# Simplified count expressions and loop bodies in the dense-layer phase and the GAT score phase

A Trainium2 kernel in raw Bass, reviewed for correctness before it was run.

## The reference

~~~python
import numpy as np
import jax
import jax.numpy as jnp
def _softmax(x, axis=-1):
    return jax.nn.softmax(x, axis=axis)
def _gelu(x):
    return jax.nn.gelu(x, approximate=True)
def _silu(x):
    return jax.nn.silu(x)
def _sigmoid(x):
    return jax.nn.sigmoid(x)
def _layernorm(x, axis=-1, eps=1e-05):
    m = jnp.mean(x, axis=axis, keepdims=True)
    v = jnp.var(x, axis=axis, keepdims=True)
    return (x - m) / jnp.sqrt(v + eps)
def _scatter_add(tgt, idx, src, axis=0):
    return tgt.at[idx].add(src)
def _segment_sum(src, seg, n):
    return jax.ops.segment_sum(src, seg, n)
kernel_name = 'mk_gnn_preln_d4_gnn_r16_cf5529'
def setup_inputs(seed: int=0):
    np.random.seed(seed)
    _w = jnp.asarray
    def _rec_inputs():
        import jax
        import jax.numpy as jnp
        _gk = jax.random.key(seed)
        x = -0.0003713 + 1 * jax.random.normal(jax.random.fold_in(_gk, 1), (3125, 256), jnp.float32)
        src = jax.random.randint(jax.random.fold_in(_gk, 2), (100000,), 0, 3125, jnp.int32)
        dst = jax.random.randint(jax.random.fold_in(_gk, 3), (100000,), 0, 3125, jnp.int32)
        _o = jnp.argsort(dst, stable=True)
        src = src[_o]
        dst = dst[_o]
        edge_attr_64 = 0.000283511 + 1.00007 * jax.random.normal(jax.random.fold_in(_gk, 12), (100000, 64), jnp.float32)
        edge_weight = jax.random.uniform(jax.random.fold_in(_gk, 14), (100000,), jnp.float32, 0.0, 1)
        return (x, src, dst, edge_attr_64, edge_weight)
    x, src, dst, edge_attr_64, edge_weight = _rec_inputs()
    def _L0_gnn_setup():
        import jax, jax.numpy as jnp
        import numpy as np
        N, E = (3125, 50000)
        NFEAT, NHID, NCLASS, HEADS = (256, 256, 64, 4)
        NEG_SLOPE = 0.2
        def gat_conv(x, src, dst, W, a_src, a_dst, b):
            H, C = a_src.shape
            h = (x @ W).reshape(-1, H, C)
            alpha_s = jnp.einsum('nhc,hc->nh', h, a_src)
            alpha_d = jnp.einsum('nhc,hc->nh', h, a_dst)
            e = jax.nn.leaky_relu(alpha_s[src] + alpha_d[dst], NEG_SLOPE)
            m = jax.ops.segment_max(e, dst, num_segments=N)
            ex = jnp.exp(e - m[dst])
            s = jax.ops.segment_sum(ex, dst, num_segments=N)
            alpha = ex / (s[dst] + 1e-16)
            out = jax.ops.segment_sum(h[src] * alpha[:, :, None], dst, num_segments=N)
            return out.reshape(-1, H * C) + b
        key = jax.random.key(seed)
        ks = jax.random.split(key, 12)
        glorot = lambda k, shape: jax.random.normal(k, shape, jnp.float32) * jnp.sqrt(2.0 / (shape[0] + shape[-1]))
        x = jax.random.normal(ks[0], (N, NFEAT), jnp.float32)
        edge_index = jax.random.randint(ks[1], (2, E), 0, N, jnp.int64)
        W1 = glorot(ks[2], (NFEAT, HEADS * NCLASS))
        att_src1 = glorot(ks[3], (HEADS, NCLASS))
        att_dst1 = glorot(ks[4], (HEADS, NCLASS))
        b1 = jnp.zeros((HEADS * NCLASS,), jnp.float32)
        W2 = glorot(ks[5], (NHID, HEADS * NCLASS))
        att_src2 = glorot(ks[6], (HEADS, NCLASS))
        att_dst2 = glorot(ks[7], (HEADS, NCLASS))
        b2 = jnp.zeros((HEADS * NCLASS,), jnp.float32)
        return {'x': x, 'edge_index': edge_index, 'W1': W1, 'att_src1': att_src1, 'att_dst1': att_dst1, 'b1': b1, 'W2': W2, 'att_src2': att_src2, 'att_dst2': att_dst2, 'b2': b2}
    _L0_gnn_all = _L0_gnn_setup()
    _L0_gnn_in = {k: v for k, v in _L0_gnn_all.items() if k in ('W1', 'att_src1', 'att_dst1', 'b1', 'W2', 'att_src2', 'att_dst2', 'b2')}
    del _L0_gnn_all
    def _L1_gnn_setup():
        import jax, jax.numpy as jnp
        import numpy as np
        N_NODES = 3125
        N_EDGES = 50000
        DIM = 256
        HEADS = 8
        DIM_OUT = 32
        key = jax.random.key(seed)
        ks = jax.random.split(key, 9)
        s = 1.0 / np.sqrt(DIM)
        inner = HEADS * DIM_OUT
        return {'x': jax.random.normal(ks[0], (N_NODES, DIM), dtype=jnp.float32), 'Wq': jax.random.uniform(ks[1], (DIM, inner), jnp.float32, -s, s), 'bq': jax.random.uniform(ks[2], (inner,), jnp.float32, -s, s), 'Wk': jax.random.uniform(ks[3], (DIM, inner), jnp.float32, -s, s), 'bk': jax.random.uniform(ks[4], (inner,), jnp.float32, -s, s), 'Wv': jax.random.uniform(ks[5], (DIM, inner), jnp.float32, -s, s), 'bv': jax.random.uniform(ks[6], (inner,), jnp.float32, -s, s), 'src': jax.random.randint(ks[7], (N_EDGES,), 0, N_NODES), 'dst': jax.random.randint(ks[8], (N_EDGES,), 0, N_NODES)}
    _L1_gnn_all = _L1_gnn_setup()
    _L1_gnn_in = {k: v for k, v in _L1_gnn_all.items() if k in ('Wq', 'bq', 'Wk', 'bk', 'Wv', 'bv')}
    del _L1_gnn_all
    def _L2_gnn_setup():
        import jax, jax.numpy as jnp
        import numpy as np
        N_NODES = 25000
        N_EDGES = 18750
        D_NODE = 256
        D_EDGE = 64
        LN_EPS = 0.001
        key = jax.random.key(seed)
        k1, k2, k3, k4 = jax.random.split(key, 4)
        node_features = jax.random.normal(k1, (N_NODES, D_NODE), dtype=jnp.float32)
        edge_index = jax.random.randint(k2, (2, N_EDGES), 0, N_NODES, dtype=jnp.int32)
        edge_features = jax.random.normal(k3, (N_EDGES, D_EDGE), dtype=jnp.float32)
        W = jax.random.normal(k4, (D_NODE + D_EDGE, D_NODE), dtype=jnp.float32) * (1.0 / np.sqrt(D_NODE + D_EDGE))
        b = jnp.zeros((D_NODE,), dtype=jnp.float32)
        gamma = jnp.ones((D_NODE,), dtype=jnp.float32)
        beta = jnp.zeros((D_NODE,), dtype=jnp.float32)
        return {'node_features': node_features, 'edge_index': edge_index, 'edge_features': edge_features, 'W': W, 'b': b, 'gamma': gamma, 'beta': beta}
    _L2_gnn_all = _L2_gnn_setup()
    _L2_gnn_in = {k: v for k, v in _L2_gnn_all.items() if k in ('W', 'b', 'gamma', 'beta')}
    del _L2_gnn_all
    def _L3_gnn_setup():
        import jax, jax.numpy as jnp
        import numpy as np
        N_NODES = 3125
        N_EDGES = 50000
        F_IN = 256
        F_OUT = 64
        HEADS = 4
        LEAKY_ALPHA = 0.2
        key = jax.random.key(seed)
        ks = jax.random.split(key, 8)
        x = jax.random.normal(ks[0], (N_NODES, F_IN), dtype=jnp.float32)
        W = jax.random.normal(ks[1], (HEADS, F_IN, F_OUT), dtype=jnp.float32) * 0.05
        a_self = jax.random.normal(ks[2], (HEADS, F_OUT), dtype=jnp.float32) * 0.05
        a_neigh = jax.random.normal(ks[3], (HEADS, F_OUT), dtype=jnp.float32) * 0.05
        bias = jnp.zeros((HEADS, F_OUT), dtype=jnp.float32)
        adj_val = jnp.ones((N_EDGES,), dtype=jnp.float32)
        edge_row = jax.random.randint(ks[4], (N_EDGES,), 0, N_NODES, dtype=jnp.int32)
        edge_col = jax.random.randint(ks[5], (N_EDGES,), 0, N_NODES, dtype=jnp.int32)
        return {'x': x, 'W': W, 'a_self': a_self, 'a_neigh': a_neigh, 'bias': bias, 'adj_val': adj_val, 'edge_row': edge_row, 'edge_col': edge_col}
    _L3_gnn_all = _L3_gnn_setup()
    _L3_gnn_in = {k: v for k, v in _L3_gnn_all.items() if k in ('W', 'a_self', 'a_neigh', 'bias')}
    del _L3_gnn_all
    return {'x': x, 'src': src, 'dst': dst, 'edge_attr_64': edge_attr_64, 'edge_weight': edge_weight, 'L0_gnn_W1': _L0_gnn_in['W1'], 'L0_gnn_att_src1': _L0_gnn_in['att_src1'], 'L0_gnn_att_dst1': _L0_gnn_in['att_dst1'], 'L0_gnn_b1': _L0_gnn_in['b1'], 'L0_gnn_W2': _L0_gnn_in['W2'], 'L0_gnn_att_src2': _L0_gnn_in['att_src2'], 'L0_gnn_att_dst2': _L0_gnn_in['att_dst2'], 'L0_gnn_b2': _L0_gnn_in['b2'], 'L1_gnn_Wq': _L1_gnn_in['Wq'], 'L1_gnn_bq': _L1_gnn_in['bq'], 'L1_gnn_Wk': _L1_gnn_in['Wk'], 'L1_gnn_bk': _L1_gnn_in['bk'], 'L1_gnn_Wv': _L1_gnn_in['Wv'], 'L1_gnn_bv': _L1_gnn_in['bv'], 'L2_gnn_W': _L2_gnn_in['W'], 'L2_gnn_b': _L2_gnn_in['b'], 'L2_gnn_gamma': _L2_gnn_in['gamma'], 'L2_gnn_beta': _L2_gnn_in['beta'], 'L3_gnn_W': _L3_gnn_in['W'], 'L3_gnn_a_self': _L3_gnn_in['a_self'], 'L3_gnn_a_neigh': _L3_gnn_in['a_neigh'], 'L3_gnn_bias': _L3_gnn_in['bias']}
def reference(x, src, dst, edge_attr_64, edge_weight, L0_gnn_W1, L0_gnn_att_src1, L0_gnn_att_dst1, L0_gnn_b1, L0_gnn_W2, L0_gnn_att_src2, L0_gnn_att_dst2, L0_gnn_b2, L1_gnn_Wq, L1_gnn_bq, L1_gnn_Wk, L1_gnn_bk, L1_gnn_Wv, L1_gnn_bv, L2_gnn_W, L2_gnn_b, L2_gnn_gamma, L2_gnn_beta, L3_gnn_W, L3_gnn_a_self, L3_gnn_a_neigh, L3_gnn_bias):
    import jax
    import jax.numpy as jnp
    def _L0_gnn_ref(x, edge_index, W1, att_src1, att_dst1, b1, W2, att_src2, att_dst2, b2):
        import jax, jax.numpy as jnp
        import numpy as np
        N, E = (3125, 50000)
        NFEAT, NHID, NCLASS, HEADS = (256, 256, 64, 4)
        NEG_SLOPE = 0.2
        def gat_conv(x, src, dst, W, a_src, a_dst, b):
            H, C = a_src.shape
            h = (x @ W).reshape(-1, H, C)
            alpha_s = jnp.einsum('nhc,hc->nh', h, a_src)
            alpha_d = jnp.einsum('nhc,hc->nh', h, a_dst)
            e = jax.nn.leaky_relu(alpha_s[src] + alpha_d[dst], NEG_SLOPE)
            m = jax.ops.segment_max(e, dst, num_segments=N)
            ex = jnp.exp(e - m[dst])
            s = jax.ops.segment_sum(ex, dst, num_segments=N)
            alpha = ex / (s[dst] + 1e-16)
            out = jax.ops.segment_sum(h[src] * alpha[:, :, None], dst, num_segments=N)
            return out.reshape(-1, H * C) + b
        loops = jnp.arange(N, dtype=edge_index.dtype)
        src = jnp.concatenate([edge_index[0], loops])
        dst = jnp.concatenate([edge_index[1], loops])
        x0 = jax.nn.relu(gat_conv(x, src, dst, W1, att_src1, att_dst1, b1))
        x2 = gat_conv(x0, src, dst, W2, att_src2, att_dst2, b2)
        return x2
    def _L1_gnn_ref(x, Wq, bq, Wk, bk, Wv, bv, src, dst):
        import jax, jax.numpy as jnp
        import numpy as np
        N_NODES = 3125
        N_EDGES = 50000
        DIM = 256
        HEADS = 8
        DIM_OUT = 32
        n = x.shape[0]
        q = (x @ Wq + bq).reshape(n, HEADS, DIM_OUT)
        k = (x @ Wk + bk).reshape(n, HEADS, DIM_OUT)
        v = (x @ Wv + bv).reshape(n, HEADS, DIM_OUT)
        scores = jnp.einsum('ehd,ehd->eh', q[src], k[dst]) / jnp.sqrt(jnp.asarray(DIM_OUT, dtype=x.dtype))
        m = jax.ops.segment_max(scores, dst, num_segments=n)
        m = jnp.where(jnp.isfinite(m), m, 0.0)
        e = jnp.exp(scores - m[dst])
        z = jax.ops.segment_sum(e, dst, num_segments=n)
        p = e / jnp.maximum(z[dst], 1e-16)
        out = jax.ops.segment_sum(v[src] * p[:, :, None], dst, num_segments=n)
        return out.reshape(n, HEADS * DIM_OUT)
    def _L2_gnn_ref(node_features, edge_index, edge_features, W, b, gamma, beta):
        import jax, jax.numpy as jnp
        import numpy as np
        N_NODES = 25000
        N_EDGES = 18750
        D_NODE = 256
        D_EDGE = 64
        LN_EPS = 0.001
        source = edge_index[0]
        target = edge_index[1]
        msgs = jnp.concatenate([node_features[source], edge_features], axis=-1)
        msgs = jax.nn.silu(msgs @ W + b)
        out = jax.ops.segment_sum(msgs, target, num_segments=node_features.shape[0])
        mean = jnp.mean(out, axis=-1, keepdims=True)
        var = jnp.mean(jnp.square(out - mean), axis=-1, keepdims=True)
        out = (out - mean) * jax.lax.rsqrt(var + LN_EPS) * gamma + beta
        return out
    def _L3_gnn_ref(x, W, a_self, a_neigh, bias, adj_val, edge_row, edge_col):
        import jax, jax.numpy as jnp
        import numpy as np
        N_NODES = 3125
        N_EDGES = 50000
        F_IN = 256
        F_OUT = 64
        HEADS = 4
        LEAKY_ALPHA = 0.2
        N = x.shape[0]
        feats = jnp.einsum('nf,hfo->hno', x, W)
        s_self = jnp.einsum('hno,ho->hn', feats, a_self)
        s_neigh = jnp.einsum('hno,ho->hn', feats, a_neigh)
        z = s_self[:, edge_row] + s_neigh[:, edge_col]
        e = jnp.where(z > 0, z, LEAKY_ALPHA * z) * adj_val[None, :]
        def seg_softmax(e_h):
            m = jax.ops.segment_max(e_h, edge_row, num_segments=N)
            ex = jnp.exp(e_h - m[edge_row])
            s = jax.ops.segment_sum(ex, edge_row, num_segments=N)
            return ex / s[edge_row]
        alpha = jax.vmap(seg_softmax)(e)
        def aggregate(alpha_h, feat_h):
            return jax.ops.segment_sum(alpha_h[:, None] * feat_h[edge_col], edge_row, num_segments=N)
        out = jax.vmap(aggregate)(alpha, feats) + bias[:, None, :]
        out = jnp.transpose(out, (1, 0, 2)).reshape(N, -1)
        return jax.nn.relu(out)
    edge_index = jnp.stack([src, dst])
    h = jnp.maximum(_layernorm(x, axis=-1), 0.0)
    x = x + _L0_gnn_ref(h, edge_index, L0_gnn_W1, L0_gnn_att_src1, L0_gnn_att_dst1, L0_gnn_b1, L0_gnn_W2, L0_gnn_att_src2, L0_gnn_att_dst2, L0_gnn_b2)
    h = jnp.maximum(_layernorm(x, axis=-1), 0.0)
    x = x + _L1_gnn_ref(h, L1_gnn_Wq, L1_gnn_bq, L1_gnn_Wk, L1_gnn_bk, L1_gnn_Wv, L1_gnn_bv, src, dst)
    h = jnp.maximum(_layernorm(x, axis=-1), 0.0)
    x = x + _L2_gnn_ref(h, edge_index, edge_attr_64, L2_gnn_W, L2_gnn_b, L2_gnn_gamma, L2_gnn_beta)
    h = jnp.maximum(_layernorm(x, axis=-1), 0.0)
    x = x + _L3_gnn_ref(h, L3_gnn_W, L3_gnn_a_self, L3_gnn_a_neigh, L3_gnn_bias, edge_weight, src, dst)
    return x
_drawn_inputs = setup_inputs
def setup_inputs(seed=0):
    import zlib
    import numpy as np
    out = dict(_drawn_inputs(seed))
    spreads = {'L0_gnn_b1': (0.0, 0.1),
     'L0_gnn_b2': (0.0, 0.1),
     'L2_gnn_b': (0.0, 0.1),
     'L2_gnn_gamma': (1.0, 0.2),
     'L2_gnn_beta': (0.0, 0.1),
     'L3_gnn_bias': (0.0, 0.1)}
    factors = {'edge_weight': 8.0,
     'L0_gnn_att_dst1': 54.784,
     'L0_gnn_att_src2': 36.567,
     'L0_gnn_att_dst2': 64.0,
     'L1_gnn_Wq': 8.0,
     'L1_gnn_bq': 64.0,
     'L1_gnn_Wk': 8.0,
     'L1_gnn_bk': 8.0,
     'L3_gnn_a_self': 8.0,
     'L3_gnn_a_neigh': 8.0}
    for name, (base, spread) in spreads.items():
        noise = np.random.default_rng([zlib.crc32(name.encode()), seed]).standard_normal(out[name].shape)
        drawn = base * np.exp(spread * noise) if base else spread * noise
        out[name] = jnp.asarray(drawn.astype(out[name].dtype))
    for name, factor in factors.items():
        out[name] = (out[name] * factor).astype(out[name].dtype)
    return out
~~~

## The kernel before

This version passed the check below.

Parts that the change does not touch are left out, as marked.

~~~python
from contextlib import ExitStack
import concourse.bass as bass
from concourse import mybir
P = 128
ALU = mybir.AluOpType
ACT = mybir.ActivationFunctionType
F32 = mybir.dt.float32
BF16 = mybir.dt.bfloat16
I32 = mybir.dt.int32
U32 = mybir.dt.uint32
AX = mybir.AxisListType
ENG = mybir.EngineType
N, D, E, DE = 3125, 256, 100000, 64
NB = -(-N // P)
NP = NB * P
GX = NB + 1
STEP = 16
HALF = 8
QUAD = 4
T = -(-(E // P + 1) // STEP) * STEP
EP = T * P
U = -(-(T + NB - 1) // STEP) * STEP
UC = -(-U // P)
UP = UC * P
TR = T // UC
TURNS = U // STEP
PADNODE = NP - 1
ACCW = D + 8
BIG = 1e30
LN_EPS = 1e-5
# ... lines 31 to 40 left out
def gnn_kernel(nc, x_in, src_in, dst_in, attr_in, ew_in, W1, as1, ad1, b1, W2, as2, ad2, b2, Wq, bq, Wk, bk, Wv, bv,
               L2W, L2b, L2g, L2be, L3W, L3as, L3an, L3b, out, upto=99, dumps=None):
    ctx = ExitStack()
    def sb(name, shape, dt=F32, c=ctx):
        return c.enter_context(nc.sbuf_tensor(name, shape, dt))
    def ps(name, shape, c, dt=F32):
        return c.enter_context(nc.psum_tensor(name, shape, dt))
    def dram(name, shape, dt=F32):
        return nc.dram_tensor(name, shape, dt, kind="Internal").ap()
    taken = [0]
    class Phase:
# ... lines 52 to 54 left out
        def sem(self, name):
            s = nc.alloc_semaphore(f"{name}_{taken[0]}")
# ... lines 57 to 172 left out
    def sort_by_source():
        with ExitStack() as c:
# ... lines 175 to 233 left out
            with ExitStack() as c2:
# ... lines 235 to 241 left out
                with nc.Block() as block:
                    @block.vector
                    def _(eng):
# ... lines 245 to 255 left out
                        eng.wait_ge(summed, T + HALF + 3)
                        st.own(eng, eng.tensor_tensor_scan(run[:, :], ones[:, 0:NB], below[:, 1, :], 0.0, ALU.mult, ALU.add))
                        st.own(eng, eng.tensor_tensor(run[:, :], run[:, :], below[:, 1, :], ALU.subtract))
                        st.own(eng, eng.tensor_tensor(start[:, :], run[:, :], below[:, 0, :], ALU.add))
                    @block.tensor
                    def _(eng):
                        eng.sem_inc(summed, HALF)
                        eng.wait_ge(hot, 2)
                        eng.matmul(hist[:, :], zero[:, :], zero[:, 0:NB], start=True, stop=False, skip_group_check=True)
                        with eng.Fori(0, T // HALF) as i:
                            for k in range(HALF):
                                eng.wait_ge(hot, i * (2 * HALF) + 2 * k + 4)
                                eng.matmul(hist[:, :], ohl[:, k, :], ohh[:, k, :], start=False, stop=False,
                                           skip_group_check=True).then_inc(summed, 1)
                        eng.matmul(hist[:, :], zero[:, :], zero[:, 0:NB], start=False, stop=True,
                                   skip_group_check=True).then_inc(summed, 1)
                        eng.wait_ge(placed, 1)
# ... lines 273 to 281 left out
            with ExitStack() as c2:
# ... lines 283 to 296 left out
                LOOPV = 2 * (1 + 4 * HALF + 3)
                TT = T // STEP
                with nc.Block() as block:
                    @block.sync
                    def _(eng):
                        with eng.Fori(0, TT) as i:
                            for h in range(2):
                                eng.wait_ge(hot, i * LOOPV + (LOOPV // 2) * (h + 1))
                                for rowbuf, rows_d in ((krow, keyrow_f), (lrow, lorow_f)):
                                    eng.dma_start(
                                        rowbuf[:, h, :],
                                        rows_d[bass.ds(i * STEP + h * HALF, HALF), :].rearrange("(o t) e -> o (t e)", o=1)
                                        .to_broadcast([P, HALF * P])).then_inc(rowin[h], 16)
                    @block.vector
                    def _(eng):
                        eng.sem_inc(hot, LOOPV)
                        with eng.Fori(0, TT) as i:
                            n = [0]
                            def own(ins, wait=False):
                                ins.then_inc(hot, 1)
                                n[0] += 1
                                if wait:
                                    eng.wait_ge(hot, i * LOOPV + (LOOPV + n[0]))
                            for h in range(2):
                                eng.wait_ge(rowin[h], i * 32 + 32)
                                own(eng.tensor_scalar(lot[:, h, :], lrow[:, h, :], iota_col[:, :], None, ALU.is_equal))
                                for k in range(h * HALF, (h + 1) * HALF + 1):
                                    if k < (h + 1) * HALF:
# ... lines 325 to 327 left out
                                        own(eng.scalar_tensor_tensor(
                                            out=junk[:, k % HALF, :], in0=krow[:, h, (k - h * HALF) * P:(k - h * HALF + 1) * P],
                                            scalar=key_e[:, t], in1=earlier[:, :], op0=ALU.is_equal, op1=ALU.mult,
                                            accum_out=rank[:, k:k + 1]))
                                    if k > h * HALF:
                                        eng.wait_ge(picked, i * STEP + k)
                                        own(eng.scalar_tensor_tensor(
                                            out=junk2[:, (k - 1) % HALF, :], in0=got[:, (k - 1) % 2, 0:NB], scalar=1.0,
                                            in1=ohh[:, k - 1, :], op0=ALU.mult, op1=ALU.mult,
                                            accum_out=before[:, k - 1:k]), wait=(k == (h + 1) * HALF))
                                hs = slice(h * HALF, (h + 1) * HALF)
# ... lines 339 to 343 left out
                    def _(eng):
                        eng.matmul(hist[:, :], ident[:, :], start[:, :], start=True, stop=False,
                                   skip_group_check=True).then_inc(count_done, 1)
                        with eng.Fori(0, TT) as i:
                            for k in range(STEP):
# ... lines 349 to 352 left out
                                eng.matmul(got[:, k % 2, 0:NB], lot[:, h, kk * P:(kk + 1) * P], base[:, k % 2, :],
                                           start=True, stop=True).then_inc(picked, 1)
                                eng.matmul(hist[:, :], ohl[:, k, :], ohh[:, k, :], start=False, stop=False,
                                           skip_group_check=True).then_inc(count_done, 1)
                    @block.scalar
# ... lines 358 to 387 left out
    def units(o):
        od = order[o]
        with ExitStack() as c:
# ... lines 391 to 421 left out
            HT = T // 2
            marks = {}
            with nc.Block() as block:
                @block.vector
                def _(eng):
# ... lines 427 to 436 left out
                    own(eng.scalar_tensor_tensor(out=cnt[:, :], in0=ends[:, 1, :], scalar=1.0, in1=ends[:, 0, :],
                                                 op0=ALU.add, op1=ALU.subtract))
                    own(eng.tensor_tensor_scan(uv[:, 0, :], ones[0:1, 0:1].to_broadcast([1, T]), cnt[:, :], 0.0,
                                               ALU.mult, ALU.add))
                    own(eng.tensor_tensor(uv[:, 0, :], uv[:, 0, :], cnt[:, :], ALU.subtract))
                    own(eng.tensor_tensor(uv[:, 1, :], ends[:, 0, :], uv[:, 0, :], ALU.subtract))
# ... lines 443 to 452 left out
                    for j in range(UC):
                        own(eng.scalar_tensor_tensor(out=junk[:, :], in0=tio[:, :], scalar=tu[:, j:j + 1],
                                                     in1=uvb[:, 1, :], op0=ALU.is_equal, op1=ALU.mult,
                                                     accum_out=gu[:, j:j + 1]))
                    own(eng.tensor_tensor(gu[:, :], gu[:, :], ucol[:, :], ALU.add))
# ... lines 458 to 460 left out
                    marks["tgi"] = st.n
                    own(eng.tensor_scalar(g128[:, :], gu[:, :], float(P), None, ALU.mult))
                    for j in range(UC):
                        eng.wait_ge(gathered, 16 * (j + 1))
# ... lines 465 to 474 left out
                    own(eng.scalar_tensor_tensor(out=ok[:, :, :], in0=rel[:, :, :], scalar=float(P), in1=ok[:, :, :],
                                                 op0=ALU.is_lt, op1=ALU.mult))
                    own(eng.scalar_tensor_tensor(out=keym[:, :, :], in0=rec[:, :, :, 0], scalar=1.0, in1=ok[:, :, :],
                                                 op0=ALU.add, op1=ALU.mult))
                    own(eng.tensor_scalar(keym[:, :, :], keym[:, :, :], -1.0, None, ALU.add))
                    marks["rows"] = st.n
# ... lines 481 to 517 left out
                    for a in range(2):
                        for h in range(2):
                            eng.matmul(pb[:, a, h, 0:HT], ones[0:1, :], uv[:, a, h * HT:(h + 1) * HT],
                                       start=True, stop=True).then_inc(mm, 1)
                    eng.wait_ge(chain, marks["rows"])
                    for k in range(3 * UC):
                        which, j = divmod(k, UC)
                        if k >= 4:
                            eng.wait_ge(copied, k - 3)
                        transpose_block(eng, pt[:, k % 4, 0:P], (rel, oth, hi)[which][:, j, :]).then_inc(turned, 1)
            ph.end()
    def dense(tag, given, norm, mats, w_ap=None, b_aps=(), scores=None, k_split=None, stores=()):
        M = len(mats)
        with ExitStack() as c:
            W = sb(f"dn_w_{tag}", [P, 2, M * D], F32, c)
            B = sb(f"dn_b_{tag}", [P, max(1, len(b_aps)), D], F32, c)
            V = sb(f"dn_v_{tag}", [P, 2, D], F32, c)
            st6 = sb(f"dn_st_{tag}", [P, NB, 6], F32, c)
            mv = sb(f"dn_mv_{tag}", [P, NB, 2], F32, c)
            rstd = sb(f"dn_rstd_{tag}", [P, NB], F32, c)
            hn = sb(f"dn_hn_{tag}", [P, 2, D], F32, c)
            hT = sb(f"dn_hT_{tag}", [P, 2, 2, P], F32, c)
            prod = sb(f"dn_prod_{tag}", [P, 2, D], F32, c)
            rest = sb(f"dn_rest_{tag}", [P, 3, D], F32, c)
            pT = ps(f"dn_pT_{tag}", [P, 2, 512], c)
            pM = ps(f"dn_pM_{tag}", [P, 3, 512], c)
            ph = Phase()
            wl, stat, std, normed, turned, relued, done, outed, saved = (
                ph.sem(n) for n in ("dn_weights", "dn_stats", "dn_std", "dn_normed", "dn_turned", "dn_relued", "dn_summed", "dn_out", "dn_saved"))
            n_w = len(w_ap) + len(b_aps) + (2 if scores else 0)
            per = 1 + M * (1 if not k_split else 1) + (5 if k_split else 0) + (4 if scores else 0)
            with nc.Block() as block:
                @block.sync
                def _(eng):
                    for dst, src in w_ap:
                        eng.dma_start(dst(W), src).then_inc(wl, 16)
                    for j, b in enumerate(b_aps):
                        eng.dma_start(B[:, j, :], flat(b).to_broadcast([P, D])).then_inc(wl, 16)
                    if scores:
                        for j, v in enumerate(scores):
                            eng.dma_start(V[:, j, :], v.rearrange("(o h) f -> o (h f)", o=1).to_broadcast([P, D]))\
                                .then_inc(wl, 16)
                    if stores:
                        eng.wait_ge(outed, per * NB + per)
                    for tile_, table in stores:
                        eng.dma_start(table.rearrange("(b p) d -> p b d", p=P), tile_[:, :, :]).then_inc(saved, 16)
                    if stores:
                        eng.wait_ge(saved, 16 * len(stores))
                @block.scalar
                def _(eng):
                    if norm:
                        eng.wait_ge(stat, NB + 1)
                        eng.activation(rstd[:, :], mv[:, :, 1], ACT.Sqrt, bias=eps[:, :]).then_inc(std, 1)
                    with eng.Fori(0, NB) as i:
                        eng.wait_ge(turned, i + 1)
                        eng.activation(hT[:, 0, :, :], pT[:, 0, 0:D].rearrange("p (k n) -> p k n", k=2), ACT.Relu)\
                            .then_inc(relued, 1)
                @block.tensor
                def _(eng):
                    eng.wait_ge(wl, 16 * n_w)
                    with eng.Fori(0, NB) as i:
                        eng.wait_ge(outed, i * per + (per + 1))
                        for k in range(2):
                            tr = eng.transpose(pT[:, 0, k * P:(k + 1) * P], hn[:, 0, k * P:(k + 1) * P], ident[:, :])
                        tr.then_inc(turned, 1)
                        eng.wait_ge(relued, i + 1)
                        for m in range(M):
                            for k in range(2):
                                mm = eng.matmul(pM[:, m, 0:D], hT[:, 0, k, :], W[:, k, m * D:(m + 1) * D],
                                                start=(k == 0), stop=(k == 1))
                        mm.then_inc(done, 1)
                @block.vector
                def _(eng):
                    eng.wait_ge(wl, 16 * n_w)
                    if norm:
                        for b in range(NB):
                            eng.bn_stats(st6[:, b, :], given[:, b, :]).then_inc(stat, 0) if False else \
                                eng.bn_stats(st6[:, b, :], given[:, b, :]).then_inc(normed, 1)
                            eng.wait_ge(normed, b + 1)
                            eng.bn_aggr(mv[:, b, :], st6[:, b, :]).then_inc(stat, 1)
                        eng.engine_nop().then_inc(stat, 1)
                        eng.wait_ge(stat, NB + 1)
                        eng.wait_ge(std, 1)
                        eng.reciprocal(rstd[:, :], rstd[:, :]).then_inc(std, 1)
                        eng.wait_ge(std, 2)
                    if k_split:
                        eng.memset(k_split[:, NB, :, :], 0.0).then_inc(outed, 1)
                        eng.wait_ge(outed, 1)
                    eng.sem_inc(outed, per - (1 if k_split else 0))
                    with eng.Fori(0, NB) as i:
                        n = [0]
                        def own(ins):
                            ins.then_inc(outed, 1)
                            n[0] += 1
                            eng.wait_ge(outed, i * per + (per + n[0]))
                        bi = bass.ds(i, 1)
                        if norm:
                            own(eng.tensor_scalar(hn[:, 0:1, :], given[:, bi, :], mv[:, bi, 0:1].rearrange("p a b -> p (a b)"),
                                                  rstd[:, bi], ALU.subtract, ALU.mult))
                        else:
                            own(copy(eng, hn[:, 0:1, :], given[:, bi, :]))
                        eng.wait_ge(done, i + 1)
                        for m, dest in enumerate(mats):
                            if dest is None:
                                own(eng.tensor_tensor(rest[:, 0, :], pM[:, m, 0:D], B[:, m, :], ALU.add))
                                ks = lambda part: k_split[:, bi, part, :].rearrange("p o n -> p (o n)")
                                own(copy(eng, ks(0), rest[:, 0, :]))
                                own(eng.tensor_tensor(rest[:, 1, :], rest[:, 0, :], ks(0), ALU.subtract))
# ... lines 626 to 628 left out
                            elif b_aps:
                                own(eng.tensor_tensor(dest[:, bi, :], pM[:, m:m + 1, 0:D], B[:, m:m + 1, :], ALU.add))
                            else:
                                own(copy(eng, dest[:, bi, :], pM[:, m:m + 1, 0:D]))
                        if scores:
                            for j in range(2):
                                own(eng.tensor_tensor(prod[:, j:j + 1, :], mats[0][:, bi, :], V[:, j:j + 1, :], ALU.mult))
                                own(eng.tensor_reduce(score_own[:, bi, 4 * j:4 * j + 4],
                                                      prod[:, j:j + 1, :].rearrange("p o (h f) -> p o h f", h=4), AX.X,
                                                      ALU.add))
            ph.end()
    def score_tables(tag, with_self, gathered_at, own_at):
        ph = Phase()
        chain = ph.sem("tab_chain")
        with ExitStack() as c:
            full = sb(f"tb_full_{tag}", [P, NB, 12], F32, c)
            r1 = sb(f"tb_r1_{tag}", [P, NB, 12], F32, c)
            parts = sb(f"tb_parts_{tag}", [P, 3, NB, 12], BF16, c)
            with nc.Block() as block:
                @block.vector
                def _(eng):
                    st = Steps(chain)
                    own = lambda ins: st.own(eng, ins)
                    g = slice(gathered_at, gathered_at + 4)
                    o = slice(own_at, own_at + 4)
                    own(eng.memset(full[:, :, :], 0.0))
                    own(eng.tensor_copy(full[:, :, 0:4], score_own[:, :, g]))
                    own(eng.tensor_copy(full[:, :, 4:8], score_own[:, :, o]))
                    if with_self:
                        own(eng.tensor_tensor(r1[:, :, 0:4], score_own[:, :, g], score_own[:, :, o], ALU.add))
                        own(eng.scalar_tensor_tensor(out=self_log[:, :, :], in0=r1[:, :, 0:4], scalar=0.2,
                                                     in1=r1[:, :, 0:4], op0=ALU.mult, op1=ALU.max))
                        own(eng.tensor_copy(full[:, :, 8:12], self_log[:, :, :]))
                    own(eng.tensor_copy(parts[:, 0], full[:, :, :]))
                    own(eng.tensor_tensor(r1[:, :, :], full[:, :, :], parts[:, 0], ALU.subtract))
                    own(eng.tensor_copy(parts[:, 1], r1[:, :, :]))
                    own(eng.tensor_tensor(r1[:, :, :], r1[:, :, :], parts[:, 1], ALU.subtract))
                    own(eng.tensor_copy(parts[:, 2], r1[:, :, :]))
                    for part in range(3):
                        own(eng.tensor_copy(a_tab[:, part, :, :], parts[:, part, :, 0:4]))
                        own(eng.tensor_copy(b_tab[:, 0:NB, part, :], parts[:, part, :, 4:12]))
        ph.end()
    def scores_gat(tag, o, with_self):
        od = order[o]
        BUILD, PICK = 2, (5 if with_self else 4)
        per = 2 * (BUILD // 1 + PICK)
        BW = 8 if with_self else 4
        with ExitStack() as c:
            rows_o = sb(f"sg_ro_{tag}", [P, 2, HALF * P], BF16, c)
            rows_r = sb(f"sg_rr_{tag}", [P, 2, HALF * P], BF16, c)
            hot_o = sb(f"sg_ho_{tag}", [P, 2, HALF * P], BF16, c)
            hot_r = sb(f"sg_hr_{tag}", [P, 2, HALF * P], BF16, c)
            hot_h = sb(f"sg_hh_{tag}", [P, HALF, NB], F32, c)
            prod = sb(f"sg_pr_{tag}", [P, 2, QUAD, NB, 4], F32, c)
            pick = sb(f"sg_pk_{tag}", [P, HALF, 4], F32, c)
            pa = ps(f"sg_pa_{tag}", [P, 2, 2, 512], c)
            pbk = ps(f"sg_pb_{tag}", [P, 2, 512], c)
            ph = Phase()
            rowin = [ph.sem(f"sg_rows{h}") for h in range(2)]
            vec, fetched = ph.sem("sg_vector"), ph.sem("sg_fetched")
            with nc.Block() as block:
                @block.sync
                def _(eng):
                    with eng.Fori(0, TURNS) as i:
                        for h in range(2):
                            eng.wait_ge(vec, i * per + 2 * (h + 1))
                            for buf, rows in ((rows_o, od["lorow"]), (rows_r, od["relrow"])):
                                eng.dma_start(buf[:, h, :], rows[bass.ds(i * STEP + h * HALF, HALF), :]
                                              .rearrange("(o t) e -> o (t e)", o=1).to_broadcast([P, HALF * P]))\
                                    .then_inc(rowin[h], 16)
                @block.vector
                def _(eng):
                    eng.sem_inc(vec, per)
                    with eng.Fori(0, TURNS) as i:
                        n = [0]
                        def own(ins, wait=True):
                            ins.then_inc(vec, 1)
                            n[0] += 1
                            if wait:
                                eng.wait_ge(vec, i * per + (per + n[0]))
                        for h in range(2):
                            eng.wait_ge(rowin[h], i * 32 + 32)
                            own(eng.tensor_scalar(hot_o[:, h, :], rows_o[:, h, :], iota_col[:, :], None, ALU.is_equal), False)
                            own(eng.tensor_scalar(hot_r[:, h, :], rows_r[:, h, :], iota_col[:, :], None, ALU.is_equal), False)
                        for h in range(2):
                            us = bass.ds(i * STEP + h * HALF, HALF)
                            own(eng.tensor_tensor(
                                hot_h[:, :, :], iota_row[:, 0:NB].rearrange("p (o n) -> p o n", o=1).to_broadcast([P, HALF, NB]),
                                od["ohi"][:, us].rearrange("p (u o) -> p u o", o=1).to_broadcast([P, HALF, NB]),
                                ALU.is_equal))
                            eng.wait_ge(fetched, i * 2 + h + 1)
                            for q in range(1):
                                own(eng.tensor_tensor(
                                    prod[:, :, :, :, :].rearrange("p a u n h -> p a (u n) h"),
                                    pa[:, h, :, 0:QUAD * NB * 4].rearrange("p a (m h) -> p a m h", h=4),
                                    hot_h[:, :, :].rearrange("p (a u) n -> p a (u n)", a=2)
                                    .rearrange("p a (m o) -> p a m o", o=1).to_broadcast([P, 2, QUAD * NB, 4]), ALU.mult))
                            own(eng.tensor_reduce(
                                pick[:, :, :], prod[:, :, :, :, :].rearrange("p a u n h -> p (a u) h n"), AX.X, ALU.add))
                            pv = pbk[:, h, 0:HALF * BW].rearrange("p (u c) -> p u c", c=BW)
                            own(eng.tensor_tensor(alpha[:, 0:4, us].rearrange("p h u -> p u h"), pick[:, :, :],
                                                  pv[:, :, 0:4], ALU.add))
                            if with_self:
                                own(copy(eng, alpha[:, 4:8, us].rearrange("p h u -> p u h"), pv[:, :, 4:8]))
                @block.tensor
                def _(eng):
                    with eng.Fori(0, TURNS) as i:
                        _, gs = nc.values_load_multi_w_load_instructions(
                            od["gof"][0:1, bass.ds(i * STEP, STEP)], engines=[ENG.PE], min_val=0, max_val=NB,
                            skip_runtime_bounds_check_because="the table is clamped to NB on the chip")
                        for h in range(2):
                            eng.wait_ge(vec, i * per + (per + 2 * (h + 1)))
                            for k in range(HALF):
                                e = slice(k * P, (k + 1) * P)
                                for part in range(3):
                                    eng.matmul(pa[:, h, k // QUAD, (k % QUAD) * NB * 4:(k % QUAD + 1) * NB * 4],
                                               hot_o[:, h, e], a_tab[:, part, :, :].rearrange("p n h -> p (n h)"),
                                               start=(part == 0), stop=(part == 2))
                                g = gs[h * HALF + k]
                                for part in range(3):
                                    mm = eng.matmul(pbk[:, h, k * BW:(k + 1) * BW], hot_r[:, h, e],
                                                    b_tab[:, bass.ds(g, 1), part, 0:BW].rearrange("p o c -> p (o c)"),
                                                    start=(part == 0), stop=(part == 2))
                            mm.then_inc(fetched, 1)
            ph.end()
    def softmax(tag, o, H, kind):
        od = order[o]
        HS = 4 if kind != "dot" else 8
        HO = 4 if kind == "weighted" else 8
        S = UC * P
        with ExitStack() as c:
# ... lines 760 to 779 left out
            HI = HO if kind != "weighted" else 4
            marks = {}
            with nc.Block() as block:
                @block.vector
                def _(eng):
# ... lines 785 to 795 left out
                    own(eng.tensor_copy(first[:, :], brk[:, 0:S]))
                    own(eng.tensor_scalar(brk[:, :], brk[:, :], -BIG, None, ALU.mult))
                    for w in range(2):
                        own(eng.tensor_reduce(col[:, w:w + 1], brk[:, w:S + w], AX.X, ALU.add))
                        own(eng.tensor_copy(brkc[:, w, :], col[:, w:w + 1].to_broadcast([P, 8])))
                    lg = tbuf[:, 0:HS, :]
                    if kind != "dot":
                        own(eng.scalar_tensor_tensor(out=lg, in0=lg, scalar=0.2, in1=lg, op0=ALU.mult, op1=ALU.max))
                    if kind == "weighted":
                        own(eng.tensor_tensor(lg, lg, wb[:, :].rearrange("p (o s) -> p o s", o=1).to_broadcast([P, HS, S]),
                                              ALU.mult))
                    if kind == "self":
                        own(eng.tensor_tensor(top[:, :, :], lg, tbuf[:, 4:8, :], ALU.max))
                        raw = top
                    else:
                        raw = tbuf
                    for h in range(HS):
# ... lines 813 to 824 left out
                    for h in range(HS):
                        own(eng.tensor_tensor_scan(wide[:, :], brk[:, 0:S], fill[:, 0:1].to_broadcast([P, S]),
                                                   carry[:, 0, h:h + 1], ALU.add, ALU.max))
                        own(eng.tensor_tensor(top[:, h, :], top[:, h, :], wide[:, :], ALU.max))
# ... lines 829 to 841 left out
                    for h in range(HS):
                        own(eng.tensor_tensor_scan(wide[:, ::-1], brk[:, S:0:-1], fill[:, 0:1].to_broadcast([P, S]),
                                                   carry[:, 1, h:h + 1], ALU.add, ALU.max))
                        own(eng.tensor_tensor(top[:, h, :], top[:, h, :], wide[:, :], ALU.max))
# ... lines 846 to 849 left out
                    if kind == "self":
                        eng.wait_ge(expd, 1)
                        own(eng.tensor_tensor(tbuf[:, 4:8, :], tbuf[:, 4:8, :],
                                              first[:, :].rearrange("p (o s) -> p o s", o=1).to_broadcast([P, 4, S]),
                                              ALU.mult))
                    marks["exp"] = st.n
                    for k in range(HO * UC):
# ... lines 857 to 861 left out
                def _(eng):
                    eng.wait_ge(chain, marks["sub"])
                    eng.activation(tbuf[:, 0:HO, :], tbuf[:, 0:HO, :], ACT.Exp,
                                   scale=float(D // H) ** -0.5 if kind == "dot" else 1.0).then_inc(expd, 1)
                @block.sync
                def _(eng):
# ... lines 868 to 890 left out
                def _(eng):
# ... lines 892 to 897 left out
                    for which, (m1, m2) in enumerate((("fwd", "c1"), ("bwd", "c2"))):
# ... lines 899 to 901 left out
                        eng.wait_ge(chain, marks[m2])
                        src = colT[0:HS, 1, 0:P] if which == 0 else colT[0:HS, 1, 1:P + 1]
                        eng.transpose(pt[:, 2, 0:HS], src, ident[0:HS, 0:HS]).then_inc(tb, 1)
                    eng.wait_ge(loaded, 16 * (4 + HI + HO))
# ... lines 906 to 948 left out
    def aggregate(tag, o, table, H, extra):
        od = order[o]
        W = D + extra
        F = D // H
        per = QUAD * 7
        after = {0: 3, 1: 6, 2: 13, 3: 20}
        with ExitStack() as c:
# ... lines 956 to 964 left out
            with nc.Block() as block:
# ... lines 966 to 969 left out
                def _(eng):
                    eng.memset(acc[:, :, :], 0.0).then_inc(vec, per)
                    eng.wait_ge(vec, per)
                    with eng.Fori(0, TURNS) as i:
# ... lines 974 to 982 left out
                        def prepare(q):
                            us = bass.ds(i * STEP + q * QUAD, QUAD)
                            own(eng.tensor_tensor(
                                hot[:, q % 2, :, :], iota_row[:, :].rearrange("p (o n) -> p o n", o=1).to_broadcast([P, QUAD, P]),
                                od["rel"][:, us].rearrange("p (u o) -> p u o", o=1).to_broadcast([P, QUAD, P]),
                                ALU.is_equal), False)
                            for j in range(QUAD):
                                eng.wait_ge(landed[q * QUAD + j], i * 16 + 16)
                            own(eng.tensor_tensor(
                                rows[:, q % 2, :, 0:D].rearrange("p u (h f) -> p u h f", h=H),
                                ring[:, q * QUAD:(q + 1) * QUAD, :].rearrange("p u (h f) -> p u h f", h=H),
                                alpha[:, 0:H, us].rearrange("p h u -> p u h").rearrange("p u (h o) -> p u h o", o=1)
                                .to_broadcast([P, QUAD, H, F]), ALU.mult), False)
                            own(eng.tensor_copy(rows[:, q % 2, :, D:W], alpha[:, 0:extra, us].rearrange("p h u -> p u h")),
                                False)
                        def add(q):
                            add_sums(eng, gs, own, lambda q, j: po[:, (q % 2) * QUAD + j:(q % 2) * QUAD + j + 1, 0:W], q, W,
# ... lines 1000 to 1017 left out
    def scores_dot(tag, o, table, k_split, H):
        od = order[o]
        F = D // H
        per = 10
        with ExitStack() as c:
# ... lines 1023 to 1025 left out
            hot = sb(f"sd_hot_{tag}", [P, 2, HALF * P], BF16, c)
            prod = sb(f"sd_prod_{tag}", [P, QUAD, D], F32, c)
            pk = ps(f"sd_pk_{tag}", [P, 8, 512], c)
            ph = Phase()
# ... lines 1030 to 1033 left out
            with nc.Block() as block:
                @block.sync
                def _(eng):
                    with eng.Fori(0, TURNS) as i:
                        for h in range(2):
                            eng.wait_ge(vec, i * per + h + 1)
                            eng.dma_start(rows_r[:, h, :], od["relrow"][bass.ds(i * STEP + h * HALF, HALF), :]
                                          .rearrange("(o t) e -> o (t e)", o=1).to_broadcast([P, HALF * P]))\
                                .then_inc(rowin[h], 16)
                @block.gpsimd
# ... lines 1044 to 1046 left out
                def _(eng):
                    eng.sem_inc(vec, per)
                    with eng.Fori(0, TURNS) as i:
# ... lines 1050 to 1055 left out
                        for h in range(2):
                            eng.wait_ge(rowin[h], i * 16 + 16)
                            own(eng.tensor_scalar(hot[:, h, :], rows_r[:, h, :], iota_col[:, :], None, ALU.is_equal), False)
                        for q in range(STEP // QUAD):
                            us = bass.ds(i * STEP + q * QUAD, QUAD)
                            for j in range(QUAD):
                                eng.wait_ge(landed[q * QUAD + j], i * 16 + 16)
                            eng.wait_ge(spread, i * 4 + q + 1)
                            own(eng.tensor_tensor(prod[:, :, :], ring[:, q * QUAD:(q + 1) * QUAD, :],
                                                  pk[:, (q % 2) * QUAD:(q % 2 + 1) * QUAD, 0:D], ALU.mult))
                            own(eng.tensor_reduce(alpha[:, 0:H, us].rearrange("p h u -> p u h"),
                                                  prod[:, :, :].rearrange("p u (h f) -> p u h f", h=H), AX.X, ALU.add))
                @block.tensor
                def _(eng):
                    with eng.Fori(0, TURNS) as i:
# ... lines 1071 to 1073 left out
                        for q in range(STEP // QUAD):
                            eng.wait_ge(vec, i * per + (per + (1, 2, 3, 5)[q]))
                            for j in range(QUAD):
                                u = q * QUAD + j
                                e = slice((u % HALF) * P, (u % HALF + 1) * P)
                                for part in range(3):
                                    mm = eng.matmul(pk[:, (q % 2) * QUAD + j, 0:D], hot[:, u // HALF, e],
                                                    k_split[:, bass.ds(gs[u], 1), part, :].rearrange("p o n -> p (o n)"),
                                                    start=(part == 0), stop=(part == 2))
                            mm.then_inc(spread, 1)
# ... lines 1084 to 1220 left out
    def finish(tag, kind, vecs=(), guard=0.0):
        H = 8 if kind == "dot_add" else 4
        F = D // H
        with ExitStack() as c:
            B = sb(f"fi_b_{tag}", [P, max(1, len(vecs)), D], F32, c)
# ... lines 1226 to 1235 left out
            with nc.Block() as block:
                @block.sync
                def _(eng):
                    for j, v in enumerate(vecs):
                        eng.dma_start(B[:, j, :], v.to_broadcast([P, D])).then_inc(loaded, 16)
                @block.vector
                def _(eng):
                    st = Steps(chain)
                    own = lambda ins: st.own(eng, ins)
                    A = acc[:, 0:NB, 0:D]
# ... lines 1246 to 1359 left out
_INS = ["x", "src", "dst", "edge_attr_64", "edge_weight", "L0_gnn_W1", "L0_gnn_att_src1", "L0_gnn_att_dst1", "L0_gnn_b1",
# ... lines 1361 to 1363 left out
def kernel(**inputs):
# ... lines 1365 to 1369 left out
    for name in _INS:
        a = np.ascontiguousarray(inputs[name])
        arrays[f"in_{name}_dram"] = a
        args.append(nc.dram_tensor(f"in_{name}_dram", a.shape, mybir.dt.from_np(a.dtype), kind="ExternalInput").ap())
    out = nc.dram_tensor("out_dram", (N, D), F32, kind="ExternalOutput").ap()
# ... lines 1375 to 1378 left out
~~~

## The change

The edit tidies `dense` and `scores_gat` without altering the work they emit. Neutral factors are dropped from the two `per` formulas, the layernorm statistics loop issues `bn_stats` through one plain statement, and the masked product in `scores_gat` is issued directly instead of from a loop of one trip. The instruction streams, semaphore increments and operand views are meant to stay as they were.

~~~diff
--- before.py
+++ after.py
@@ -544,9 +544,9 @@
             ph = Phase()
             wl, stat, std, normed, turned, relued, done, outed, saved = (
                 ph.sem(n) for n in ("dn_weights", "dn_stats", "dn_std", "dn_normed", "dn_turned", "dn_relued", "dn_summed", "dn_out", "dn_saved"))
             n_w = len(w_ap) + len(b_aps) + (2 if scores else 0)
-            per = 1 + M * (1 if not k_split else 1) + (5 if k_split else 0) + (4 if scores else 0)
+            per = 1 + M + (5 if k_split else 0) + (4 if scores else 0)
             with nc.Block() as block:
                 @block.sync
                 def _(eng):
                     for dst, src in w_ap:
@@ -590,10 +590,9 @@
                 def _(eng):
                     eng.wait_ge(wl, 16 * n_w)
                     if norm:
                         for b in range(NB):
-                            eng.bn_stats(st6[:, b, :], given[:, b, :]).then_inc(stat, 0) if False else \
-                                eng.bn_stats(st6[:, b, :], given[:, b, :]).then_inc(normed, 1)
+                            eng.bn_stats(st6[:, b, :], given[:, b, :]).then_inc(normed, 1)
                             eng.wait_ge(normed, b + 1)
                             eng.bn_aggr(mv[:, b, :], st6[:, b, :]).then_inc(stat, 1)
                         eng.engine_nop().then_inc(stat, 1)
                         eng.wait_ge(stat, NB + 1)
@@ -670,9 +669,9 @@
         ph.end()
     def scores_gat(tag, o, with_self):
         od = order[o]
         BUILD, PICK = 2, (5 if with_self else 4)
-        per = 2 * (BUILD // 1 + PICK)
+        per = 2 * (BUILD + PICK)
         BW = 8 if with_self else 4
         with ExitStack() as c:
             rows_o = sb(f"sg_ro_{tag}", [P, 2, HALF * P], BF16, c)
             rows_r = sb(f"sg_rr_{tag}", [P, 2, HALF * P], BF16, c)
@@ -716,14 +715,13 @@
                                 hot_h[:, :, :], iota_row[:, 0:NB].rearrange("p (o n) -> p o n", o=1).to_broadcast([P, HALF, NB]),
                                 od["ohi"][:, us].rearrange("p (u o) -> p u o", o=1).to_broadcast([P, HALF, NB]),
                                 ALU.is_equal))
                             eng.wait_ge(fetched, i * 2 + h + 1)
-                            for q in range(1):
-                                own(eng.tensor_tensor(
-                                    prod[:, :, :, :, :].rearrange("p a u n h -> p a (u n) h"),
-                                    pa[:, h, :, 0:QUAD * NB * 4].rearrange("p a (m h) -> p a m h", h=4),
-                                    hot_h[:, :, :].rearrange("p (a u) n -> p a (u n)", a=2)
-                                    .rearrange("p a (m o) -> p a m o", o=1).to_broadcast([P, 2, QUAD * NB, 4]), ALU.mult))
+                            own(eng.tensor_tensor(
+                                prod[:, :, :, :, :].rearrange("p a u n h -> p a (u n) h"),
+                                pa[:, h, :, 0:QUAD * NB * 4].rearrange("p a (m h) -> p a m h", h=4),
+                                hot_h[:, :, :].rearrange("p (a u) n -> p a (u n)", a=2)
+                                .rearrange("p a (m o) -> p a m o", o=1).to_broadcast([P, 2, QUAD * NB, 4]), ALU.mult))
                             own(eng.tensor_reduce(
                                 pick[:, :, :], prod[:, :, :, :, :].rearrange("p a u n h -> p (a u) h n"), AX.X, ALU.add))
                             pv = pbk[:, h, 0:HALF * BW].rearrange("p (u c) -> p u c", c=BW)
                             own(eng.tensor_tensor(alpha[:, 0:4, us].rearrange("p h u -> p u h"), pick[:, :, :],
~~~

## The check

The check is the build for the chip, then a run in the instruction-level simulator with its race detector on. The run must end, and the outputs must be finite and agree with the reference within bounds. The ways it can end:

A. it passes
B. a data race: two accesses to the same memory (SBUF, PSUM or DRAM) that nothing orders, a PSUM bank conflict among them
C. a semaphore race: a wait that different increments can meet, or an increment or clear that is not ordered with a wait and can change what the wait sees
D. deadlock or hang: instructions wait on each other for ever, whether the build finds the cycle, the simulator stops, or the run times out
E. NaN or inf turns up in an output or on the way
F. wrong values: finite, but they differ from the reference by more than the check allows
G. a read of memory that was never written or still holds another tile's data, or an access out of bounds
H. the build refuses the kernel: no space, an operand or instruction that the hardware rules do not allow, or a check of the builder such as low-precision accumulation
I. the chip stops the program with an error

## The review, before the run

The four edits are taken in order of risk. For each, the question is whether the emitted program changes.

**`per` in `dense`.** `M * (1 if not k_split else 1)` equals M whether or not `k_split` is given, so the value is unchanged.
- It also matches the `own` calls in one trip: one for `hn`, one per matrix, and four for scores (two products, two reduces).
- The `k_split` branch has three visible calls for one matrix. Its remaining three would lie in lines 626 to 628, which the diff does not touch. One call plus five extra fits the formula.
- Before the loop, `sem_inc(outed, per - (1 if k_split else 0))` plus the memset's increment gives exactly `per`.
- PE's wait `i * per + (per + 1)` is met by the `hn` write of trip i.
- The store wait `per * NB + per` is the final total.

**`bn_stats` statement.** In `X.then_inc(stat, 0) if False else Y.then_inc(normed, 1)`, Python never evaluates the first arm. Only the second `bn_stats` was ever emitted, with one increment of `normed`; the new line emits the same.
- `wait_ge(normed, b + 1)` still orders `st6` before `bn_aggr`.
- `stat` reaches 25 from the aggregates plus 1 from `engine_nop`, which is NB + 1 = 26. ScalarE waits for that value before `Sqrt`. No increment of `stat` was lost, because the zero increment never existed.
- `std` goes to 1 from ScalarE and 2 from `reciprocal`, as before.

**`per` in `scores_gat`.** `BUILD // 1` is 2, so `per` is 2 * (2 + 5) = 14 with self and 2 * (2 + 4) = 12 without.
- Calls per trip are four hot builds plus, for each half, `hot_h`, product, reduce, alpha add and an optional copy. That is 4 + 10 = 14 or 4 + 8 = 12.
- The DMA wait `i * per + 2 * (h + 1)` is covered by the initial `sem_inc(vec, per)` on trip 0. Later it means the previous trip's two hot builds of half h are done, so the row buffers are free.
- PE's wait `i * per + (per + 2 * (h + 1))` is met by this trip's hot builds for half h.

**Removed `for q in range(1)`.** The body used no `q`, and no later statement in that block reads one. It ran once per half and still does. The dedented call stays inside `for h in range(2)`, after `eng.wait_ge(fetched, i * 2 + h + 1)` and before the `tensor_reduce`.
- `own` keeps its default wait, so `prod` is complete before the reduce reads it.
- Views: QUAD * NB = 100. `prod` is [P, 2, 100, 4], `pa` sliced to 400 columns gives [P, 2, 100, 4], and `hot_h` becomes [P, 2, 100, 1] broadcast to 4. The shapes agree.

**Reuse and PSUM.**
- `pa` uses four banks of 512 fp32 and `pbk` two. 400 columns, and at most 64 in `pbk`, fit in a bank.
- PE writes `pa[:, h]` again only after the next trip's hot builds. VectorE issues those after its waited reads of both halves.
- `hot_o` and `hot_r` are rewritten only after both `fetched` waits of the trip before.
- In `dense`, `pM` is rewritten only after the next trip's `hn`, which follows the waited reads of `pM`.

**Names and scope.** No variable lost its definition: `BUILD`, `PICK`, `M`, `stat` and `normed` are all still bound. No buffer, semaphore, dtype or engine changed, so numerics and space are those of the version that passed.

The place deserving least trust is the dedented product, since a wrong indent there would change the count against `per`. As written it runs once per half, so the count holds. Every edit reduces to the same calls in the same order with the same integers.

Chances: A 98%, B 0.3%, C 0.3%, D 0.4%, E 0.1%, F 0.4%, G 0.1%, H 0.3%, I 0.1%.

Forecast: A

## The result

The version passed the check.

## Which parts matter

Each of these was run through the same check:

- the change without its part at lines 548 to 548 (from `per = 1 + M * (1 if not k_split else 1) + (5 if k_split else 0) + (4 i`) of the kernel before: passed the check
- the change without its part at lines 594 to 595 (from `eng.bn_stats(st6[:, b, :], given[:, b, :]).then_inc(stat, 0) if False `) of the kernel before: passed the check
- the change without its part at lines 674 to 674 (from `per = 2 * (BUILD // 1 + PICK)`) of the kernel before: passed the check

## Why

The version holds because each edit leaves the emitted calls, their order and their integers as they were. The check result agrees. Three runs, each with one edit put back to its old text, also passed. The fourth edit, the removed one-trip loop, has no such run, but the version before kept that loop and passed, and the full change drops it and passes.

**`per` in `dense`.** The old factor `(1 if not k_split else 1)` is 1 on both arms, so `per = 1 + M + (5 if k_split else 0) + (4 if scores else 0)` has the same value. The count must match the `own` calls of one trip, because the waits on `outed` in the loops are built from it: `eng.wait_ge(outed, i * per + (per + n[0]))` on VectorE and `eng.wait_ge(outed, i * per + (per + 1))` on TensorE. A value one too small would let later trips' waits pass early, so TensorE could read `hn` before it is written. A value one too large would leave VectorE waiting on trip 1 for an increment that only it can give. Neither variant was run.

**Layernorm statistics.** `X if False else Y` never evaluates X, so the old text emitted one `bn_stats` with `.then_inc(normed, 1)`, and the new line emits the same. `eng.wait_ge(normed, b + 1)` still orders the write of `st6` before `bn_aggr` reads it. The 25 aggregates and the `engine_nop` bring `stat` to 26, which is `NB + 1`. Keeping the dead arm instead would have left `normed` at 0, so nothing would meet VectorE's first `eng.wait_ge(normed, b + 1)` (not run).

**`per` in `scores_gat`.** `BUILD // 1` is 2, so `per` is 14 with self and 12 without. One trip makes four hot builds plus five or four calls for each half, which gives the same totals.

**The masked product.** The loop body did not use `q`. The dedented call stays inside `for h in range(2)`, between `eng.wait_ge(fetched, i * 2 + h + 1)` and the `tensor_reduce`. That wait orders the matmuls into `pa[:, h]` before the read, and the default wait in `own` orders `prod` before the reduce.

One indent too few on the call alone would be a Python indentation error, because the `tensor_reduce` after it is indented deeper. Had the product been moved after the `h` loop, the first reduce of trip 0 would read `prod` before this phase wrote it, and with self a trip would make 13 increments against `per` of 14. At the first waited call of trip 1, `vec` would reach 14 + 13 + 5 = 32 while the wait asks for 33, so VectorE would wait for ever if the run got that far. Moving the call above the `fetched` wait would instead read `pa` with nothing ordering it after TensorE's matmuls of that half. Neither was run.

**Reuse.** TensorE rewrites `pa[:, h]` after `eng.wait_ge(vec, i * per + (per + 2 * (h + 1)))`. That value is reached only after VectorE has finished every waited call of the trip before, its reads of `pa` and `pbk` included.

**Not settled.** Lines 626 to 628 hold part of the `k_split` branch, so its count of six calls cannot be completed from the visible text. The change does not touch them, and the same `per` passed before. No listing of the emitted instructions is shown, so identity of the two programs rests on reading the code.

## On a chip

No chip run is shown, so timing and chip-side numerics stay open for both versions alike. One example is the `Sqrt` activation behind `rstd`: the Trainium skill's "ScalarE: Activation LUTs" gives sqrt a loose error budget and advises measuring it, and nothing shown says how closely the simulator follows the chip's tables. By the code, the edit adds no operand, engine or semaphore that would raise a new question.

## The review in hindsight

The forecast was right. The deciding step was to treat each edit as a question of whether the emitted program changes, then to count the result against the waits: 4 + 10 = 14 and 4 + 8 = 12 for `scores_gat`, 25 + 1 = 26 for `stat`, and `per - 1` plus the memset for `outed`.

It also named the place where a slip was most likely, the dedented product, and closed it by position: inside `for h in range(2)`, after the `fetched` wait and before the reduce. It stated openly that three of the `k_split` calls would lie in lines that are left out, and leaned there on the unchanged value of `per`, which is sound for this edit. One reason was loose: a wrong indent on that call alone would be a Python error and not a changed count, because the `tensor_reduce` follows it at the old indent. This does not touch the forecast.

## What to carry to other kernels

In a tidy-up of a kernel with hand-written semaphores, evaluate the old and new expressions to integers and recount the increments per loop trip against every wait built from them. For a conditional statement, find which arm was really emitted and check that its semaphore and amount are the ones kept. For a removed loop, check that it made exactly one trip, that its index was unused, and that the dedented call keeps its enclosing loop and its place between the wait before it and the reader after it.
